# A change to a kernel

A Trainium2 kernel in raw Bass. Each change is traced through the code before it is run; then its result is given, and at the end why.

## The inputs

From the reference program:

~~~python
kernel_name = 'mk_cond_seq_d2_seqx_r8_5b48ae'
~~~

The reference program's inputs, by name, type and shape:

~~~text
x: float32 [32, 128, 128]
cond_1024: float32 [32, 128]
mask_BxSxSx11_ik0: int32 [32, 128, 128, 11]
L0_cond_W_mod: float32 [128, 768]
L0_cond_b_mod: float32 [768]
L0_cond_W_qkv: float32 [128, 3072]
L0_cond_W_out: float32 [1024, 128]
L0_cond_b_out: float32 [128]
L0_cond_W1: float32 [128, 512]
L0_cond_b1: float32 [512]
L0_cond_W2: float32 [512, 128]
L0_cond_b2: float32 [128]
L1_cond_W_self: float32 [128, 256]
L1_cond_b_self: float32 [128]
L1_cond_w_bias: float32 [11]
L1_cond_b_bias: float32 []
L1_cond_Wq: float32 [2, 128, 128]
L1_cond_bq: float32 [2, 128]
L1_cond_Wk: float32 [2, 128, 128]
L1_cond_bk: float32 [2, 128]
L1_cond_Wout: float32 [2, 16, 8, 128]
L1_cond_bout: float32 [2, 128]
~~~

## The kernel

This version passes the check below. Parts that the changes do not touch are left out, as marked.

~~~python
import numpy as np
import concourse.bass as bass
from concourse import mybir
from contextlib import ExitStack
B, T, D = 32, 128, 128
PAIRS = B // 2
HEADS, DH = 16, 64
INNER = HEADS * DH
CHUNKS = INNER // 128
MLP = 512
MCH = MLP // 128
EPS = 1e-5
# ... lines 13 to 20 left out
BM = 2 * NG
# ... lines 22 to 30 left out
class Programs:
    def __init__(self, sync=None, gpsimd=None, tensor=None, scalar=None, vector=None, **parts):
        self.sync, self.gpsimd, self.tensor, self.scalar, self.vector = sync, gpsimd, tensor, scalar, vector
        self.parts = parts
# ... lines 35 to 37 left out
def zero_wait(eng, s, value):
    if not isinstance(value, int) or value > 0:
        eng.wait_ge(s, value)
KEPT = 11
def setup_phase(nc, g, a, ctx):
    def sb(name, shape, dt=F32):
        return ctx.enter_context(nc.sbuf_tensor(name, shape, dt))
    def sem(name):
        return ctx.enter_context(nc.semaphore(name))
    cT = sb("cT_sb", [128, B])
# ... lines 48 to 57 left out
    col_ps = g.bank[0][:, 0:5 * B].rearrange("p (j b) -> p j b", j=5)
    row_ps = g.bank[1][0:B, 0:256].rearrange("p (j f) -> p j f", j=2)
    SPLIT = 512
    PARTS = 3 * INNER // SPLIT
    ORDER = (0, 2, 1, 3, 4, 5)
    cond_loaded = sem("cond_loaded")
    wmod_loaded = sem("wmod_loaded")
    wself_loaded = sem("wself_loaded")
    wqkv_loaded = [sem(f"wqkv_loaded{n}") for n in range(PARTS)]
    w1_loaded = sem("w1_loaded")
    small_loaded = sem("small_loaded")
    b_modT_loaded = sem("b_modT_loaded")
    rows_stored = sem("rows_stored")
    sig_exp = sem("sig_exp")
    silu_steps = sem("silu_steps")
    cols_ready = sem("cols_ready")
    rows_ready = sem("rows_ready")
    cols_saved = sem("cols_saved")
# ... lines 76 to 90 stand in the diff
        kept = [(g.w_out[:], a["w_out"].rearrange("(c p) f -> p c f", c=CHUNKS)),
                (g.b1T[:], a["b1T"]), (g.w2[:], a["w2"].rearrange("(c p) f -> p c f", c=MCH)),
                (g.gqk_w[:], a["gqkT"]), (g.gqk_b[:], a["gbT"]), (g.gout_w[:], a["w_goutT"]),
                (g.b_self[:], a["b_self"].partition_broadcast(128)),
                (g.b_gout[:], a["b_gout"].partition_broadcast(128)),
                (g.w_bias[:], a["w_bias"].partition_broadcast(128)),
                (g.b_bias[:], a["b_bias"].partition_broadcast(128)),
                (g.blockmask[:], a["blockmask"])]
        assert len(kept) == KEPT
        for dst, src in kept:
            sp.dma_start(dst, src).then_inc(g.kept_loaded, 16)
    def gpsimd(pool):
        pool.memset(g.ident[:], 0.0).then_inc(ident_steps, 1)
        pool.wait_ge(ident_steps, 1)
        pool.affine_select(out=g.ident[:], in_=g.ident[:], compare_op=ALU.not_equal, fill=1.0, base=0,
                           pattern=[[-1, 128]], channel_multiplier=1).then_inc(ident_steps, 1)
# ... lines 107 to 109 left out
        for dst, src in small:
            pool.dma_start(dst, src).then_inc(small_loaded, 16)
# ... lines 112 to 116 left out
    def scalar(act):
        act.wait_ge(cond_loaded, 16)
        act.activation(sigT[:], cT[:], ACT.Exp, scale=-1.0).then_inc(sig_exp, 1)
        for n in ORDER:
            act.wait_ge(wqkv_loaded[n], 16)
            cols = slice(n * SPLIT, (n + 1) * SPLIT)
            act.activation(g.wq_hi[:, cols], w_raw[:, cols], ACT.Copy,
                           scale=QSCALE if n < 2 else 1.0).then_inc(hi_ready, 1)
        act.wait_ge(w1_loaded, 16)
        act.activation(g.w1_hi[:], w1_raw[:], ACT.Copy).then_inc(hi_ready, 1)
    def make_silu(dve):
        dve.wait_ge(sig_exp, 1)
        dve.tensor_scalar(sigT[:], sigT[:], 1.0, None, ALU.add).then_inc(silu_steps, 1)
        dve.wait_ge(silu_steps, 1)
# ... lines 131 to 146 stand in the diff
        dve.tensor_copy(rows[:, 2, :], row_ps[:, 1, :]).then_inc(g.row_steps, 1)
        dve.wait_ge(g.row_steps, 2)
        dve.tensor_tensor(rows[:, 1, :], rows[:, 0, :], b_out[:], ALU.mult).then_inc(g.row_steps, 1)
    def split(dve, k):
        n = ORDER[k]
        cols = slice(n * SPLIT, (n + 1) * SPLIT)
        dve.wait_ge(hi_ready, k + 1)
        dve.scalar_tensor_tensor(out=g.wq_lo[:, cols], in0=w_raw[:, cols],
                                 scalar=QSCALE if n < 2 else 1.0,
                                 in1=g.wq_hi[:, cols].bitcast(F32),
                                 op0=ALU.mult, op1=ALU.subtract).then_inc(g.split_ready, 1)
    def split_w1(dve):
# ... lines 159 to 176 stand in the diff
    TS = T // PAIRS
    CELLS = BM + ROWCH * TS
    raw = g.early[:, 0:CELLS * L].bitcast(I32).rearrange("p (r l) -> p r l", l=L)
    val = g.early[:, CELLS * L:2 * CELLS * L].rearrange("p (r l) -> p r l", l=L)
    off = g.early[:, 0:PAIRS * BM]
    cells_loaded = sem("e_cells_loaded")
    cells_cast = sem("e_cells_cast")
    cells_summed = sem("e_cells_summed")
    cells_weighted = sem("e_cells_weighted")
    labels_summed = sem("e_labels_summed")
# ... lines 187 to 192 left out
    def sums_of(i, which):
        at = bass.ds(i * TS, TS) if not isinstance(i, int) else slice(i * TS, i * TS + TS)
        return g.sums[:, which].rearrange("p (j t) -> p j t", j=CELLS // TS)[:, :, at]
    def load(sp, i):
        toks = bass.ds(i * TS, TS) if not isinstance(i, int) else slice(i * TS, i * TS + TS)
        sp.dma_start(raw[:, 0:BM, :].rearrange("p r l -> p (r l)"),
                     adj_p[i][:, :, 0:NG, :].rearrange("b t m l -> t b (m l)")).then_inc(cells_loaded, 16)
        for c in range(ROWCH):
            dst = raw[:, BM + c * TS:BM + c * TS + TS, :].rearrange("p t l -> p (t l)")
            rows = g.adj[8 * c:8 * c + 8, 0:MAIN, toks, :] if c < 4 else g.adj[:, MAIN:NG, toks, :]
            sp.dma_start(dst, rows.rearrange("b m t l -> b m (t l)")).then_inc(cells_loaded, 16)
    def cast(act, i):
        act.wait_ge(cells_loaded, i * (16 * LOADS) + 16 * LOADS)
        zero_wait(act, labels_summed, i)
# ... lines 207 to 219 left out
    def turn_sums(pe):
        pe.wait_ge(labels_summed, PAIRS)
        for which in range(2):
            for c in range(ROWCH):
                last = pe.transpose(g.bank[which][:, c * T:c * T + T],
                                    g.sums[:, which, PAIRS * BM + c * T:PAIRS * BM + c * T + T], g.ident[:])
        last.then_inc(sums_turned, 1)
    def make_bias(dve):
        first = slice(0, PAIRS * BM)
# ... lines 229 to 233 left out
        dve.tensor_copy(g.sums[:, 0, first].rearrange("p (i j k) -> p i j k", i=PAIRS, k=TS),
                        off.rearrange("p (j i k) -> p i j k", i=PAIRS, k=TS)).then_inc(g.edges_made, 1)
    def make_turned_bias(dve):
        first = slice(0, PAIRS * BM)
        by_row = lambda t, m: t.rearrange("p (r m) -> p r m", m=m)
        from_rows = lambda bank: [(by_row(bank[:, 0:4 * T], MAIN), slice(0, MAIN)),
                                  (by_row(bank[:, 4 * T:5 * T], REST), slice(MAIN, NG))]
        dve.wait_ge(g.edges_made, 1)
        dve.wait_ge(sums_turned, 1)
        for src, at in from_rows(g.bank[0]):
# ... lines 244 to 246 left out
        for src, at in from_rows(g.bank[1]):
# ... lines 248 to 254 left out
def attention_phase(nc, g, ctx, setup, ffn, graph, edges):
    def sb(name, shape, dt=F32):
        return ctx.enter_context(nc.sbuf_tensor(name, shape, dt))
    def sem(name):
        return ctx.enter_context(nc.semaphore(name))
# ... lines 260 to 271 left out
    qk = g.wide[:].rearrange("p (c w b t) -> p c w b t", c=CHUNKS, w=2, b=2)
# ... lines 273 to 280 left out
    s_ps = [g.bank[n][:].rearrange("p (e j k) -> p e j k", e=2, j=4) for n in range(2)]
    t_ps = [g.bank[2][:, 512 * n:512 * n + 512] for n in range(2)]
    proj_ps = [g.bank[3][:, 512 * n:512 * n + 512] for n in range(2)]
# ... lines 284 to 295 left out
    proj_full = [sem(f"proj_full{n}") for n in range(2)]
    proj_saved = [sem(f"proj_saved{n}") for n in range(2)]
# ... lines 298 to 304 left out
    V1, XT, OUT, QK0, QK1, V0 = ((0, 1), 2, 3, (4, 5, 6, 7), (8, 9, 11, 12), (10, 13))
    TASKS = 14
    def in_body(i, k):
        if i < 0:
            return k not in V1 + (OUT,)
        if i == PAIRS:
            return k == OUT
        return k in V1 or (i > 0 if k == OUT else i < PAIRS - 1)
    def task_count(i, k):
        if not isinstance(i, int):
            return (i - 1) * (TASKS // 2) + task_count(1, k)
        done = [(j, t) for j in range(-1, i + 1) for t in range(k % 2, TASKS, 2) if in_body(j, t)]
        return sum(1 for task in done if task <= (i, k))
    def wait_saved(eng, i, k):
        eng.wait_ge(proj_saved[k % 2], task_count(i, k))
    def wait_bank(eng, i, k):
        zero_wait(eng, proj_saved[k % 2], task_count(i, k) - 1)
    def more(i, k):
# ... lines 323 to 329 stand in the diff
    def load_x(eng, i):
        eng.dma_start(x_in[:], g.x_p[i]).then_inc(x_loaded, 16)
    def load_residual(eng, i):
        for dst, src in ((x_gb, g.x_p[i]), (gate, g.rows_p[i][:, 0, :].partition_broadcast(128)),
                         (gate_b, g.rows_p[i][:, 1, :].partition_broadcast(128))):
            eng.dma_start(dst[:], src).then_inc(residual_loaded, 16)
    def sync(sp):
        def body(i):
            if more(i, 2):
                sp.wait_ge(xhat_ready, i * 2 + 4)
                load_x(sp, i + 2)
            if more(i, -1):
                wait_saved(sp, i, OUT)
                sp.dma_start(g.x1_p[i - 1], x1[:]).then_inc(x1_stored, 16)
                load_residual(sp, i)
# ... lines 345 to 350 stand in the diff
        load_x(sp, 1)
        setup.parts["wait_rows"](sp)
        load_residual(sp, 0)
        sp.wait_ge(g.split_ready, 6)
        edges.parts["load"](sp, 0)
        run_bodies(sp, body)
    def gpsimd(pool):
        def add_bias(i):
            pool.wait_ge(residual_loaded, i * 48 + 48)
            pool.tensor_tensor(x_gb[:], x_gb[:], gate_b[:], ALU.add).then_inc(x_gb_ready, 1)
        def rstd_of(i):
            pool.wait_ge(ln_stats_made, i * 4 + 4)
            pool.tensor_tensor(rstd[:], meanvar[:, :, 1], ln_const[:, 0], ALU.add).then_inc(ln_var_eps, 1)
            pool.wait_ge(ln_var_eps, i + 1)
            pool.tensor_tensor(rstd[:], rstd[:], ln_const[:, 1], ALU.pow).then_inc(ln_rstd_made, 1)
        def normalise(i, unit):
            par = unit % 2
            pool.wait_ge(rsum_ready, i * 4 + (unit + 1))
            for grp in range(2):
                heads = slice(4 * grp, 4 * grp + 4)
                pool.tensor_tensor(p[:, par, heads, :], p[:, par, heads, :],
                                   p_rsum[:, par, heads].unsqueeze(2).broadcast_to([128, 4, T]),
# ... lines 373 to 378 stand in the diff
                pool.wait_ge(x1_stored, i * 16)
            add_bias(i)
            normalise(i, 3)
            if more(i, 2):
                rstd_of(i + 2)
            if more(i, 1):
                normalise(i, 4)
        setup.gpsimd(pool)
        pool.memset(ln_const[:, 0], EPS).then_inc(ln_const_set, 1)
        pool.memset(ln_const[:, 1], -0.5).then_inc(ln_const_set, 1)
        pool.wait_ge(ln_const_set, 2)
        rstd_of(0)
# ... lines 391 to 397 stand in the diff
        wait_saved(pool, PAIRS, OUT)
        pool.dma_start(g.x1_p[PAIRS - 1], x1[:]).then_inc(g.x1_last_stored, 16)
    def tensor(pe):
        def turn_x(i):
            pe.wait_ge(xhat_ready, i * 2 + 4)
            wait_bank(pe, i, XT)
# ... lines 404 to 417 stand in the diff
            wait_bank(pe, i, k)
            cols = slice(2 * INNER + half * 512, 2 * INNER + half * 512 + 512)
            toks = slice(b * T, b * T + T)
            dst = proj_ps[k % 2]
            pe.matmul(dst, xT_hi[:, toks], g.wq_hi[:, cols], start=True, stop=False)
            pe.matmul(dst, xT_hi[:, toks], g.wq_lo[:, cols], start=False, stop=False)
            pe.matmul(dst, xT_lo[:, toks], g.wq_hi[:, cols], start=False,
                      stop=True).then_inc(proj_full[k % 2], 1)
        def scores(i, unit, qk_body, qk_tasks):
# ... lines 427 to 429 left out
            zero_wait(pe, exp_done, i * 32 + (unit - 1) * 8)
            for j in range(4):
                for e in range(2):
                    rows = slice(64 * e, 64 * e + 64)
                    c = 4 * half + j
                    last = pe.matmul(s_ps[par][:, e, j, :], qk[rows, c, 0, b, :], qk[rows, c, 1, b, :],
                                     start=True, stop=True)
            last.then_inc(scores_ready, 1)
        def turn_p(i, unit, grp):
# ... lines 439 to 441 left out
            for m in range(4):
                last = pe.transpose(t_ps[grp][:, m * T:m * T + T], p[:, par, 4 * grp + m, :], g.ident[:])
            last.then_inc(turn_full[grp], 1)
        def probs_v(i, unit):
# ... lines 446 to 448 left out
            else:
                wait_saved(pe, i - 1, V0[b])
            pe.wait_ge(turn_saved[0], i * 8 + (2 * unit + 2))
            pe.wait_ge(turn_saved[1], i * 4 + (unit + 2))
            for j in range(4):
                for e in range(2):
                    head = 8 * half + 2 * j + e
                    last = pe.matmul(t_ps[0][64 * e:64 * e + 64, j * T:j * T + T],
                                     v[:, b, head * DH:head * DH + DH], pT[:, 2 * j + e, :],
                                     start=True, stop=True)
# ... lines 459 to 464 stand in the diff
                    last = pe.matmul(proj_ps[1][:, b * D:b * D + D], oT[:, b, c, :], g.w_out[:, c, :],
                                     start=(c == 0), stop=(c == CHUNKS - 1))
            last.then_inc(proj_full[1], 1)
        def body(i):
            nxt = more(i, 1)
            scores(i, 2, i - 1, QK1)
            turn_p(i, 0, 0)
            turn_p(i, 0, 1)
            project_v(i, V1[0], 1, 0)
            project_v(i, V1[1], 1, 1)
            if nxt:
                turn_x(i)
            probs_v(i, 0)
            if more(i, -1):
                project_out(i)
            scores(i, 3, i - 1, QK1)
            turn_p(i, 1, 0)
            if nxt:
                pe.wait_ge(xT_split, i * 2 + 4)
                project_qk(i, QK0[0])
            turn_p(i, 1, 1)
            if nxt:
                for k in QK0[1:]:
                    project_qk(i, k)
            probs_v(i, 1)
            if nxt:
                project_qk(i, QK1[0])
                scores(i, 4, i, QK0)
            turn_p(i, 2, 0)
            turn_p(i, 2, 1)
            if nxt:
                project_qk(i, QK1[1])
                project_v(i, V0[0], 0, 0)
            probs_v(i, 2)
            if nxt:
                scores(i, 5, i, QK0)
            turn_p(i, 3, 0)
            if nxt:
                project_qk(i, QK1[2])
            turn_p(i, 3, 1)
            if nxt:
                project_qk(i, QK1[3])
                project_v(i, V0[1], 0, 1)
            probs_v(i, 3)
# ... lines 509 to 519 stand in the diff
        project_v(-1, V0[0], 0, 0)
        pe.wait_ge(g.row_steps, 2)
        scores(0, 1, -1, QK0)
# ... lines 523 to 530 stand in the diff
        def save(i, k, dst):
            act.wait_ge(proj_full[k % 2], task_count(i, k))
            act.activation(dst, proj_ps[k % 2], ACT.Copy).then_inc(proj_saved[k % 2], 1)
        def save_qk(i, k):
            c = (QK0 + QK1).index(k)
            save(i, k, qk[:, c].rearrange("p w b t -> p (w b t)"))
        def save_v(i, k, half, b):
            save(i, k, v[:, b, half * 512:half * 512 + 512])
        def save_turned(i, unit):
            act.wait_ge(turn_full[1], i * 4 + (unit + 1))
# ... lines 541 to 550 left out
        def body(i):
            nxt = more(i, 1)
            save_turned(i, 0)
            save_v(i, V1[0], 1, 0)
            save_v(i, V1[1], 1, 1)
            exps(i, 2, 0, 8)
            edges.parts["cast"](act, i)
            if nxt:
                save_qk(i, QK0[0])
            save_turned(i, 1)
            if nxt:
                save_qk(i, QK0[1])
            exps(i, 3, 0, 2)
            if nxt:
                save_qk(i, QK0[2])
            exps(i, 3, 2, 2)
            if nxt:
                save_qk(i, QK0[3])
            exps(i, 3, 4, 4)
            if nxt:
                save_qk(i, QK1[0])
            save_turned(i, 2)
            if nxt:
                save_qk(i, QK1[1])
                exps(i, 4, 0, 4)
                save_v(i, V0[0], 0, 0)
                exps(i, 4, 4, 4)
                save_qk(i, QK1[2])
            save_turned(i, 3)
            if not nxt:
                ffn.parts["load_gelu"](act)
            if nxt:
                exps(i, 5, 0, 2)
                save_qk(i, QK1[3])
                exps(i, 5, 2, 6)
                save_v(i, V0[1], 0, 1)
        setup.scalar(act)
# ... lines 588 to 598 stand in the diff
            dve.wait_ge(x_loaded, i * 16 + 16)
            for b in range(2):
                dve.bn_stats(stats[:, b, :], x_in[:, b, :]).then_inc(ln_stats_made, 1)
        def ln_aggregate():
            for b in range(2):
                dve.bn_aggr(meanvar[:, b, :], stats[:, b, :]).then_inc(ln_stats_made, 1)
        def ln_apply(i):
            dve.wait_ge(ln_rstd_made, i + 1)
            for b in range(2):
                dve.tensor_scalar(xhat[:, b, :], x_in[:, b, :], meanvar[:, b, 0:1], rstd[:, b:b + 1],
                                  ALU.subtract, ALU.mult).then_inc(xhat_ready, 1)
        def modulate(i):
            dve.tensor_copy(shsc[:], g.modT[:, bass.ds(i * 2 + 2, 2), 0:2]
                            if not isinstance(i, int) else g.modT[:, 2 * i + 2:2 * i + 4, 0:2]
                            ).then_inc(shsc_ready, 1)
            dve.wait_ge(shsc_ready, i + 2)
            dve.wait_ge(proj_full[0], task_count(i, XT))
            xT = proj_ps[0][:, 0:2 * T]
# ... lines 617 to 619 left out
            last.then_inc(proj_saved[0], 1)
# ... lines 621 to 624 left out
        def row_max(i, unit):
            par = unit % 2
            dve.wait_ge(scores_ready, i * 4 + (unit + 1))
            dve.tensor_reduce(out=neg_max[:, par, :].rearrange("p (e j) -> p e j", e=2), in_=s_ps[par],
                              op=ALU.max, axis=AX.X, negate=True).then_inc(max_ready, 1)
        def invert_sums(i, unit):
            par = unit % 2
            dve.wait_ge(exp_done, i * 32 + (8 * unit + 8))
            dve.reciprocal(p_rsum[:, par, :], p_sum[:, par, :]).then_inc(rsum_ready, 1)
# ... lines 634 to 641 left out
        def residual(i):
            flat = lambda t: t[:].rearrange("p b f -> p (b f)")
            dve.wait_ge(x_gb_ready, i)
            dve.wait_ge(proj_full[1], task_count(i, OUT))
            out = proj_ps[1][:, 0:2 * D]
            dve.tensor_tensor(out, out, flat(gate), ALU.mult).then_inc(gated, 1)
            dve.wait_ge(gated, i)
            dve.tensor_tensor(flat(x1), out, flat(x_gb), ALU.add).then_inc(proj_saved[1], 1)
        def body(i):
            nxt, second_next = more(i, 1), more(i, 2)
            row_max(i, 2)
            invert_sums(i, 1)
            save_turned(i, 0)
            if nxt:
                modulate(i)
            edges.parts["sum_cells"](dve, i)
            if more(i, -1):
                residual(i)
            save_oT(i, 0)
            invert_sums(i, 2)
            row_max(i, 3)
            save_turned(i, 1)
            edges.parts["sum_labels"](dve, i)
            save_oT(i, 1)
            if second_next:
                ln_moments(i + 2)
            invert_sums(i, 3)
            if nxt:
                row_max(i, 4)
            if second_next:
                dve.wait_ge(ln_stats_made, i * 4 + 10)
            save_turned(i, 2)
            if second_next:
                ln_aggregate()
            save_oT(i, 2)
            if not nxt:
                ffn.parts["moments_first"](dve)
            if nxt:
                row_max(i, 5)
                invert_sums(i, 4)
            save_turned(i, 3)
            if second_next:
                ln_apply(i + 2)
            save_oT(i, 3)
# ... lines 686 to 713 stand in the diff
        residual(PAIRS)
    return Programs(sync=sync, gpsimd=gpsimd, tensor=tensor, scalar=scalar, vector=vector)
def step_from(s, k):
    return Step(s.half + (s.par + k) // 2, (s.par + k) % 2)
def more(s, k):
    return not isinstance(s.n, int) or 0 <= s.n + k < PAIRS
def at(s, n):
    return isinstance(s.n, int) and s.n == n
def ffn_phase(nc, g, ctx, graph, edges):
    def sb(name, shape, dt=F32):
        return ctx.enter_context(nc.sbuf_tensor(name, shape, dt))
    def sem(name):
        return ctx.enter_context(nc.semaphore(name))
# ... lines 727 to 745 left out
    hid_ps = [g.bank[n][:].rearrange("p (c t) -> p c t", c=MCH) for n in range(2)]
    turn_ps = g.bank[2][:, 0:2 * T]
    back_ps = g.bank[2][:, 512:512 + 2 * D]
    out_ps = [g.bank[3][:, 512 * n:512 * n + 2 * T] for n in range(2)]
# ... lines 750 to 769 left out
    def run_bodies(eng, body, start_graph):
        for n in range(-1, 4):
            body(Step(n // 2, n % 2))
        with eng.Fori(2, PAIRS // 2 - 2) as r:
            body(Step(r, 0))
            body(Step(r, 1))
        for n in range(PAIRS - 4, PAIRS + 2):
            if n == PAIRS + 1 and start_graph:
                start_graph(eng)
            body(Step(n // 2, n % 2))
    def sync(sp):
        def load_x(s):
            sp.dma_start(x_in[:, s.par], g.x1_p[s.n]).then_inc(x_loaded[s.par], 16)
        def body(s):
            if more(s, 4):
                sp.wait_ge(xhat_ready, step_from(s, 2).n * 2 + 2)
                load_x(step_from(s, 4))
# ... lines 787 to 789 left out
        sp.wait_ge(g.x1_stored, (PAIRS - 1) * 16)
# ... lines 791 to 804 left out
        def body(s):
            if more(s, 2) and not at(s, -1):
                rstd_of(step_from(s, 2))
            if more(s, -2):
                store(step_from(s, -2))
                if more(s, 0):
                    load_res(s)
# ... lines 812 to 821 left out
    def tensor(pe):
        def turn(s):
            pe.wait_ge(xhat_ready, s.n * 2 + 2)
            zero_wait(pe, modulated, s.n)
            for b in range(2):
                last = pe.transpose(turn_ps[:, b * T:b * T + T], xhat[:, b, :], g.ident[:])
            last.then_inc(turned, 1)
        def hidden(s, first):
            if first == 0:
                pe.wait_ge(xT_split, s.n * 2 + 2)
            for c in range(first, first + 2):
                dst, cols = hid_ps[s.par][:, c, :], slice(c * 128, c * 128 + 128)
                pe.matmul(dst, g.w1_hi[:, cols], xT_hi[:], start=True, stop=False)
                pe.matmul(dst, g.w1_hi[:, cols], xT_lo[:], start=False, stop=False)
                last = pe.matmul(dst, g.w1_lo[:, cols], xT_hi[:], start=False, stop=True)
            last.then_inc(hid_full, 1)
        def output(s):
            pe.wait_ge(gelu_done, s.n * 4 + 4)
            zero_wait(pe, gated, s.n - 1)
# ... lines 841 to 844 left out
        def turn_back(s):
            pe.wait_ge(gated, s.n + 1)
            zero_wait(pe, x2_ready, s.n)
            for b in range(2):
                last = pe.transpose(back_ps[:, b * D:b * D + D], gatedT[:, b, :], g.ident[:])
            last.then_inc(turned_back, 1)
        def body(s):
            if more(s, 0):
                hidden(s, 0)
            if more(s, 1):
                turn(step_from(s, 1))
            if more(s, 0):
                hidden(s, 2)
            if at(s, PAIRS):
                output(step_from(s, -1))
                turn_back(step_from(s, -2))
                return
            if more(s, -2):
                turn_back(step_from(s, -2))
            if more(s, -1):
                output(step_from(s, -1))
        def start_graph(pe):
            pe.wait_ge(gated, PAIRS - 1)
            graph.parts["turn_first"](pe)
            pe.wait_ge(gelu_done, PAIRS * 4)
            edges.parts["turn_sums"](pe)
            graph.parts["features_first"](pe)
        run_bodies(pe, body, start_graph)
    def load_table(act, func, inc):
        act.wait_ge(g.kept_loaded, KEPT * 16)
        act.activation(table_seen[:], g.b1T[:, 0:1], func).then_inc(inc, 1)
    def scalar(act):
# ... lines 877 to 881 left out
        def modulate(s):
            act.wait_ge(mod_cols_ready, s.n + 1)
            act.wait_ge(turned, s.n + 1)
            zero_wait(act, xT_split, s.n * 2)
# ... lines 886 to 889 left out
        def gate(s):
            act.wait_ge(gate_cols_ready, s.n + 1)
            act.wait_ge(out_full, s.n + 1)
            zero_wait(act, turned_back, s.n)
# ... lines 894 to 897 left out
        def body(s):
            if more(s, 0):
                gelu(s, 0)
            if more(s, 1):
                modulate(step_from(s, 1))
            if more(s, 0):
                gelu(s, 2)
            if at(s, PAIRS - 1):
                load_table(act, ACT.Exp, tables_loaded)
            if more(s, -1):
                gate(step_from(s, -1))
        run_bodies(act, body, graph.parts["save_first"])
    def vector(dve, part=None):
# ... lines 911 to 923 left out
        def copy_cols(dst, s, ready):
            at = bass.ds(s.n * 2, 2) if not isinstance(s.n, int) else slice(2 * s.n, 2 * s.n + 2)
            dve.tensor_copy(dst[:, s.par], g.modT[:, at, :]).then_inc(ready, 1)
        def split(s):
            flat = xT[:].rearrange("p b t -> p (b t)")
            dve.wait_ge(modulated, s.n + 1)
            zero_wait(dve, hid_full, s.n * 2)
# ... lines 931 to 933 left out
        def residual(s):
            flat = lambda t: t[:, s.par].rearrange("p b f -> p (b f)")
            dve.wait_ge(res_loaded[s.par], s.half * 16 + 16)
            zero_wait(dve, x2_stored[s.par], s.half * 16)
            dve.wait_ge(turned_back, s.n + 1)
            dve.tensor_tensor(flat(x2), back_ps, flat(x_res), ALU.add).then_inc(x2_ready, 1)
        def body(s):
            if more(s, 2) and not at(s, -1):
                moments(step_from(s, 2))
            if more(s, 1) and not at(s, -1):
                copy_cols(mod_cols, step_from(s, 1), mod_cols_ready)
            if more(s, -1):
                copy_cols(gate_cols, step_from(s, -1), gate_cols_ready)
            if more(s, -2):
                residual(step_from(s, -2))
            if more(s, 1):
                split(step_from(s, 1))
            if more(s, 2):
                normalise(step_from(s, 2))
        if part == "moments":
            moments(Step(0, 0))
            return
        if part == "normalise":
# ... lines 957 to 960 left out
        run_bodies(dve, body, graph.parts["self_first"])
# ... lines 962 to 965 left out
def graph_phase(nc, g, ctx, edges):
    def sb(name, shape, dt=F32):
        return ctx.enter_context(nc.sbuf_tensor(name, shape, dt))
    def sem(name):
        return ctx.enter_context(nc.semaphore(name))
    def sems(name):
        return [sem(f"{name}{n}") for n in range(2)]
    HC = 128 // NG
# ... lines 974 to 1002 left out
    aff_ps = [g.bank[n][:].rearrange("p (d c) -> p d c", d=2)[:, :, 0:HM]
              .rearrange("p d (h m) -> p d h m", h=GH) for n in range(2)]
    out_ps = [g.bank[n][:, 0:2 * GH * GW].rearrange("p (d h v) -> p d h v", d=2, h=GH) for n in range(2)]
    wT_ps = [g.bank[2][:, 512 * n:512 * n + GCH * T] for n in range(2)]
    misc_ps = [g.bank[3][:, 512 * (1 - n):512 * (1 - n) + 512] for n in range(2)]
# ... lines 1008 to 1031 left out
    K, XT, Q, SELF, V, SELFT = (0, 1, 2, 3, (4, 6), 5)
    PER_PAIR = (4, 3)
    def task_count(s, k):
        return s.n * PER_PAIR[k % 2] + (k // 2 + 1)
    def wait_saved(eng, s, k):
        eng.wait_ge(misc_saved[k % 2], task_count(s, k))
    def wait_full(eng, s, k):
        eng.wait_ge(misc_full[k % 2], task_count(s, k))
        return misc_ps[k % 2], misc_saved[k % 2]
    def wait_free(eng, s, k):
        zero_wait(eng, misc_saved[k % 2], task_count(s, k) - 1)
        return misc_ps[k % 2], misc_full[k % 2]
    def run_bodies(eng, body, start=-1):
        for n in range(start, 4):
            body(Step(n // 2, n % 2))
        with eng.Fori(2, PAIRS // 2 - 2) as r:
            body(Step(r, 0))
            body(Step(r, 1))
        for n in range(PAIRS - 4, PAIRS + 1):
# ... lines 1051 to 1054 left out
    def bias_at(s, b):
        at = s.n * BM + b * NG
        return slice(at, at + NG) if isinstance(s.n, int) else bass.ds(at, NG)
    def mask_values(pool):
        pool.memset(v_mask[:], 1.0).then_inc(mask_steps, 1)
        pool.wait_ge(mask_steps, 1)
        steps = 1
        for c in range(GCH):
            heads = min(HC, GH - c * HC)
            part = v_mask[:, c * HC:c * HC + heads, :]
            for base, mult, step_h in ((0, 1, -NG), (NG - 1, -1, NG)):
                pool.affine_select(out=part, in_=part, compare_op=ALU.is_ge, fill=0.0, base=base,
                                   pattern=[[step_h, heads], [0, GD]], channel_multiplier=mult
                                   ).then_inc(mask_steps, 1)
                steps += 1
                pool.wait_ge(mask_steps, steps)
    def set_constants(dve):
        dve.wait_ge(g.kept_loaded, KEPT * 16)
# ... lines 1073 to 1079 left out
    def sync(sp):
# ... lines 1081 to 1084 left out
        def body(s):
            if more(s, 4):
                done = step_from(s, 2)
                sp.wait_ge(self_add_ready, done.n * 2 + 2)
                load(step_from(s, 4))
# ... lines 1090 to 1092 left out
        for n in range(2):
            sp.wait_ge(g.x2_stored[n], PAIRS // 2 * 16)
        body(Step(-1, 0))
        run_bodies(sp, body)
    def gpsimd(pool):
# ... lines 1098 to 1110 left out
        def add_output_bias(s):
            zero_wait(pool, o_added, s.n * 2 - 2)
# ... lines 1113 to 1120 left out
        def body(s):
            if more(s, 1):
                block_keys(step_from(s, 1), 0)
                block_keys(step_from(s, 1), 1)
            if more(s, -1):
                sum_outputs(step_from(s, -1))
            if more(s, 1):
                add_output_bias(step_from(s, 1))
            if more(s, -1):
                store(step_from(s, -1))
                if more(s, 1):
                    load_res(step_from(s, 1))
# ... lines 1133 to 1138 left out
        for n in range(2):
            pool.wait_ge(y_stored[n], PAIRS // 2 * 16)
    def tensor(pe, part=None):
        def turn_x(s):
            pe.wait_ge(x_loaded[s.par], s.half * 16 + 16)
            bank, full = wait_free(pe, s, XT)
            for b in range(2):
                last = pe.transpose(bank[:, b * T:b * T + T], x_in[:, s.par, b, :], g.ident[:])
            last.then_inc(full, 1)
        def self_features(s):
            bank, full = wait_free(pe, s, SELF)
            for b in range(2):
                last = pe.matmul(bank[:, b * D:b * D + D], xT[:, b * T:b * T + T], g.w_self[:, 0, :],
                                 start=True, stop=True)
            last.then_inc(full, 1)
        def turn_self(s):
            bank, full = wait_free(pe, s, SELFT)
            for b in range(2):
                last = pe.transpose(bank[:, b * T:b * T + T], self_nat[:, s.par, b, :], g.ident[:])
            last.then_inc(full, 1)
        def keys(s):
            wait_saved(pe, s, SELFT)
            bank, full = wait_free(pe, s, K)
            for d in range(2):
                last = pe.matmul(bank[:, d * BM:d * BM + BM], g.gqk_w[:, 2 + d, :],
                                 selfT[:, :, 0:NG], start=True, stop=True)
            last.then_inc(full, 1)
        def queries(s):
            bank, full = wait_free(pe, s, Q)
            for d in range(2):
                last = pe.matmul(bank[:, d * 2 * T:d * 2 * T + 2 * T], g.gqk_w[:, d, :],
                                 selfT[:].rearrange("p b t -> p (b t)"), start=True, stop=True)
            last.then_inc(full, 1)
        def values(s, b):
            pe.wait_ge(kv6_ready, s.n + 1)
            bank, full = wait_free(pe, s, V[b])
            pe.matmul(bank[0:KC, 0:2 * GH * GD], kvT6[:, b].rearrange("p h m -> p (h m)"),
                      g.gout_w[:].rearrange("p d v -> p (d v)"), start=True, stop=True).then_inc(full, 1)
        def affinity(s, b):
# ... lines 1178 to 1180 left out
            zero_wait(pe, o_ready, unit_count(s, b) - 2)
# ... lines 1182 to 1185 left out
        def turn_w(s, b):
            pe.wait_ge(exp_done, unit_count(s, b))
            for d in range(2):
                zero_wait(pe, wT_saved[d], unit_count(s, b) - 1)
                flat = w[:, b, d].rearrange("p h m -> p (h m)")
                for c in range(GCH):
                    rows = min(KC, HM - c * KC)
                    last = pe.transpose(wT_ps[d][0:rows, c * T:c * T + T], flat[:, c * KC:c * KC + rows],
                                        g.ident[:])
                last.then_inc(wT_full[d], 1)
        def weights_v(s, b):
            wait_saved(pe, s, V[b])
            for d in range(2):
                pe.wait_ge(wT_saved[d], unit_count(s, b))
                for c in range(GCH):
                    rows = min(KC, HM - c * KC)
                    heads = slice(c * HC, c * HC + rows // NG)
# ... lines 1203 to 1207 left out
        def body(s):
            here, nxt, second = more(s, 0), more(s, 1), more(s, 2)
            if nxt:
                keys(step_from(s, 1))
            if here:
                turn_w(s, 0)
                affinity(s, 1)
            if nxt:
                queries(step_from(s, 1))
            if second:
                turn_x(step_from(s, 2))
            if here:
                weights_v(s, 0)
            if nxt:
                values(step_from(s, 1), 0)
            if second:
                self_features(step_from(s, 2))
            if here:
                turn_w(s, 1)
            if nxt:
                affinity(step_from(s, 1), 0)
                values(step_from(s, 1), 1)
            if second:
                turn_self(step_from(s, 2))
            if here:
                weights_v(s, 1)
        if part == "turn":
            turn_x(zero)
            return
        if part == "features":
# ... lines 1238 to 1242 left out
    def scalar(act, first=False):
# ... lines 1244 to 1259 left out
        def save_k(s):
            zero_wait(act, k_block_ready, s.n * 2)
# ... lines 1262 to 1279 left out
        def body(s):
            here, nxt, second = more(s, 0), more(s, 1), more(s, 2)
            if nxt:
                save_k(step_from(s, 1))
            if here:
                save_wT(s, 0)
            if nxt:
                copy_keys(step_from(s, 1))
            if nxt:
                save_q(step_from(s, 1))
            if second:
                save_xT(step_from(s, 2))
            if here:
                weights(s, 1)
            if here:
                save_wT(s, 1)
            if second:
                save_selfT(step_from(s, 2))
            if nxt:
                weights(step_from(s, 1), 0)
# ... lines 1300 to 1305 left out
    def vector(dve, first=False):
# ... lines 1307 to 1319 left out
        def save_self(s):
            dve.wait_ge(self_add_ready, s.n * 2 + 2)
            zero_wait(dve, self_b_ready, s.n - 1)
# ... lines 1323 to 1325 left out
        def save_v(s, b):
            src, saved = wait_full(dve, s, V[b])
            dve.tensor_tensor(v_block[:, s.par, b, :, :, 0:GD],
                              src[0:KC, 0:2 * GH * GD].rearrange("p (d h v) -> p d h v", d=2, h=GH),
                              v_mask[:].unsqueeze(1).broadcast_to([KC, 2, GH, GD]), ALU.mult).then_inc(saved, 1)
# ... lines 1331 to 1343 left out
        def invert_sums(s, b):
            dve.wait_ge(out_full, unit_count(s, b))
            dve.reciprocal(r_sum[:, b], out_ps[b][:, :, :, GD]).then_inc(r_sum_ready, 1)
# ... lines 1347 to 1351 left out
        def finish(s):
            dve.wait_ge(o_added, s.n * 2 + 2)
            dve.wait_ge(res_loaded[s.par], s.half * 16 + 16)
            zero_wait(dve, y_stored[s.par], s.half * 16)
# ... lines 1356 to 1358 left out
        def body(s):
            here, nxt, second = more(s, 0), more(s, 1), more(s, 2)
            if more(s, -1):
                invert_sums(step_from(s, -1), 1)
                save_out(step_from(s, -1), 1)
            if here:
                add_bias(s, 1)
                shift_scores(s, 1)
            if second:
                sum_rows(step_from(s, 2))
            if here:
                invert_sums(s, 0)
            if nxt:
                save_v(step_from(s, 1), 0)
            if second:
                find_nonzero(step_from(s, 2))
            if here:
                save_out(s, 0)
            if second:
                add_self_terms(step_from(s, 2))
                save_self(step_from(s, 2))
            if nxt:
                add_bias(step_from(s, 1), 0)
                save_v(step_from(s, 1), 1)
                shift_scores(step_from(s, 1), 0)
            if more(s, -1):
                finish(step_from(s, -1))
        if first:
# ... lines 1387 to 1389 left out
            edges.parts["make_bias"](dve)
            save_self(zero)
            edges.parts["make_turned_bias"](dve)
# ... lines 1393 to 1395 left out
    return Programs(sync=sync, gpsimd=gpsimd, tensor=tensor, scalar=scalar, vector=vector, mask_values=mask_values,
                    set_constants=set_constants,
                    turn_first=lambda pe: tensor(pe, "turn"), features_first=lambda pe: tensor(pe, "features"),
                    save_first=lambda act: scalar(act, True), self_first=lambda dve: vector(dve, True))
def build(nc, a):
    with ExitStack() as ctx:
        def sb(name, shape, dt=F32):
            return ctx.enter_context(nc.sbuf_tensor(name, shape, dt))
# ... lines 1404 to 1412 left out
        g.ident = sb("ident", [128, 128])
        g.modT = sb("modT", [128, B, COLS])
        g.wq_hi = sb("w_qkv_hi", [128, 3 * INNER], F32R)
# ... lines 1416 to 1430 left out
        g.kept_loaded = ctx.enter_context(nc.semaphore("kept_loaded"))
        g.row_steps = ctx.enter_context(nc.semaphore("row_steps"))
        g.split_ready = ctx.enter_context(nc.semaphore("split_ready"))
# ... lines 1434 to 1437 left out
        g.sums = sb("edge_sums", [128, 2, PAIRS * BM + ROWCH * T])
        g.edges_made = ctx.enter_context(nc.semaphore("edges_made"))
        g.wide = sb("wide", [128, CHUNKS * 2 * 2 * T])
        g.bank = [ctx.enter_context(nc.psum_tensor(f"banks{n}", [128, 1024], F32)) for n in range(4)]
        setup = setup_phase(nc, g, a, ctx)
# ... lines 1443 to 1445 left out
        attention = attention_phase(nc, g, ctx, setup, ffn, graph, edges)
# ... lines 1447 to 1472 left out
def kernel(**inputs):
# ... lines 1474 to 1481 left out
    laid = {
        "x": t["x"], "cT": t["cond_1024"].T, "mask": t["mask_BxSxSx11_ik0"],
# ... lines 1484 to 1505 left out
~~~

## The check

Each version is built for the chip and then run in the instruction-level simulator with its race detector on. The run must end, and the outputs must be finite and agree with the reference within bounds. A version can fail by a data race, a semaphore race, a deadlock, NaN or inf, wrong values, a read of memory that it has not written, or a refusal by the build. The simulator fills memory that was never written with NaN and refuses most reads of bytes that still belong to an earlier tile. The race detector takes semaphore waits and drains, with what follows from them, as order. Queue order serves between TensorE's matmuls and transposes, except in the row-tile case below; on another engine it does not order a compute instruction's write after an earlier compute instruction's read, whatever the distance. It also counts as data races, when nothing orders them, two engines on one PSUM bank and 32-partition quadrant, reads included; two matmuls from different row tiles of one tiling mode into one bank and quadrant; and two Pool instructions in which different Q7 cores both read or both write the same 16 partitions, the cores being counted from each operand's start partition. A wait on an engine's compute instruction covers its earlier compute instructions. Most reads of SBUF or PSUM bytes last written under another tensor's name are refused, padding included.

## Change 1, to the kernel above

~~~diff
--- before.py
+++ after.py
@@ -76,15 +76,17 @@
     hi_ready = sem("hi_ready")
     ident_steps = sem("ident_steps")
     COL_OF = (0, 1, 3, 4, 5)
+    WARM = 16
     ROW_OF = 2
+    def load_condition(sp):
+        sp.dma_start(cT[:], a["cT"]).then_inc(cond_loaded, 16)
     def sync(sp):
-        sp.dma_start(cT[:], a["cT"]).then_inc(cond_loaded, 16)
         sp.dma_start(w_mod[:], a["w_mod"].rearrange("p (j f) -> p j f", j=6)).then_inc(wmod_loaded, 16)
         sp.dma_start(b_modT[:], a["b_modT"]).then_inc(b_modT_loaded, 16)
         for n in ORDER:
             sp.dma_start(w_raw[:, n * SPLIT:(n + 1) * SPLIT],
                          a["w_qkv"][:, n * SPLIT:(n + 1) * SPLIT]).then_inc(wqkv_loaded[n], 16)
-            if n == 0:
+            if n == ORDER[2]:
                 sp.dma_start(g.w_self[:],
                              a["w_selfT"].rearrange("(j p) f -> p j f", j=2)).then_inc(wself_loaded, 16)
         sp.dma_start(w1_raw[:], a["w1"]).then_inc(w1_loaded, 16)
@@ -131,16 +133,18 @@
         dve.reciprocal(siluT[:], sigT[:]).then_inc(silu_steps, 1)
         dve.wait_ge(silu_steps, 2)
         dve.tensor_tensor(siluT[:], siluT[:], cT[:], ALU.mult).then_inc(silu_steps, 1)
-    def save_columns(dve):
+    def save_columns(dve, part):
         dve.wait_ge(cols_ready, 1)
         dve.wait_ge(b_modT_loaded, 16)
-        for n, j in enumerate(COL_OF):
+        for n, j in list(enumerate(COL_OF))[part]:
             last = dve.tensor_scalar(g.modT[:, :, n], col_ps[:, n, :], b_modT[:, j:j + 1],
                                      float(n in (1, 3)), ALU.add, ALU.add)
         last.then_inc(cols_saved, 1)
+    def wait_first_columns(dve):
         dve.wait_ge(cols_saved, 1)
     def save_rows(dve):
         dve.wait_ge(small_loaded, 16 * 3)
+        dve.wait_ge(cols_saved, 2)
         dve.tensor_scalar(g.modT[:, :, 5], g.modT[:, :, 4], b2T[:], None, ALU.mult)
         dve.wait_ge(rows_ready, 1)
         dve.tensor_tensor(rows[:, 0, :], row_ps[:, 0, :], b_gate[:], ALU.add).then_inc(g.row_steps, 1)
@@ -159,18 +163,27 @@
         dve.wait_ge(hi_ready, PARTS + 1)
         dve.tensor_tensor(g.w1_lo[:], w1_raw[:], g.w1_hi[:].bitcast(F32), ALU.subtract).then_inc(g.split_ready, 1)
     def tensor(pe):
+        pe.wait_ge(ident_steps, 2)
+        for n in range(WARM):
+            pe.matmul(g.bank[2][:, 0:128], g.ident[:], g.ident[:], start=True, stop=True)
         pe.wait_ge(silu_steps, 3)
         pe.wait_ge(wmod_loaded, 16)
         for n, j in enumerate(COL_OF):
             last = pe.matmul(col_ps[:, n, :], w_mod[:, j, :], siluT[:], start=True, stop=True)
         last.then_inc(cols_ready, 1)
+    def make_rows(pe):
         pe.matmul(row_ps[:, 0, :], siluT[:], w_mod[:, ROW_OF, :], start=True, stop=True)
         pe.wait_ge(wself_loaded, 16)
         pe.matmul(row_ps[:, 1, :], cT[:], g.w_self[:, 1, :], start=True, stop=True).then_inc(rows_ready, 1)
-        pe.wait_ge(ident_steps, 2)
+    def wait_high(pe, steps):
+        pe.wait_ge(hi_ready, steps)
+    def wait_columns(pe):
+        pe.wait_ge(cols_saved, 2)
     return Programs(sync=sync, gpsimd=gpsimd, tensor=tensor, scalar=scalar, store_rows=store_rows, wait_rows=wait_rows,
                     make_silu=make_silu, save_columns=save_columns, save_rows=save_rows, split=split,
-                    split_w1=split_w1)
+                    split_w1=split_w1, make_rows=make_rows,
+                    wait_columns=wait_columns, wait_high=wait_high, wait_first_columns=wait_first_columns,
+                    load_condition=load_condition)
 def edge_phase(nc, g, ctx):
     def sem(name):
         return ctx.enter_context(nc.semaphore(name))
@@ -323,7 +336,8 @@
         return not isinstance(i, int) or 0 <= i + k < PAIRS
     def run_bodies(eng, body):
         body(0)
-        with eng.Fori(1, PAIRS - 2) as i:
+        body(1)
+        with eng.Fori(2, PAIRS - 2) as i:
             body(i)
         body(PAIRS - 2)
         body(PAIRS - 1)
@@ -345,6 +359,7 @@
             if more(i, 1):
                 edges.parts["wait_raw_free"](sp, i + 1)
                 edges.parts["load"](sp, i + 1)
+        setup.parts["load_condition"](sp)
         load_x(sp, 0)
         setup.sync(sp)
         sp.wait_ge(xhat_ready, 2)
@@ -373,6 +388,8 @@
                                    ALU.mult).then_inc(p_ready, 1)
         def body(i):
             normalise(i, 1)
+            if isinstance(i, int) and i == 0:
+                pool.wait_ge(g.kept_loaded, KEPT * 16)
             edges.parts["weigh"](pool, i)
             normalise(i, 2)
             if more(i, -1):
@@ -391,7 +408,6 @@
         rstd_of(1)
         setup.parts["store_rows"](pool)
         normalise(0, 0)
-        pool.wait_ge(g.kept_loaded, KEPT * 16)
         run_bodies(pool, body)
         ffn.parts["rstd_first"](pool)
         graph.parts["mask_values"](pool)
@@ -404,14 +420,17 @@
             for b in range(2):
                 last = pe.transpose(proj_ps[0][:, b * T:b * T + T], xhat[:, b, :], g.ident[:])
             last.then_inc(proj_full[0], 1)
-        def project_qk(i, k):
+        def project_qk(i, k, split_steps=(0, 0)):
             c = (QK0 + QK1).index(k)
             wait_bank(pe, i, k)
             for which in range(2):
                 dst = proj_ps[k % 2][:, which * 256:which * 256 + 256]
                 cols = slice(which * INNER + c * 128, which * INNER + c * 128 + 128)
+                if split_steps[which]:
+                    setup.parts["wait_high"](pe, split_steps[which])
                 pe.matmul(dst, g.wq_hi[:, cols], xT_hi[:], start=True, stop=False)
                 pe.matmul(dst, g.wq_hi[:, cols], xT_lo[:], start=False, stop=False)
+                zero_wait(pe, g.split_ready, split_steps[which])
                 last = pe.matmul(dst, g.wq_lo[:, cols], xT_hi[:], start=False, stop=True)
             last.then_inc(proj_full[k % 2], 1)
         def project_v(i, k, half, b):
@@ -459,6 +478,9 @@
             last.then_inc(turn_full[0], 1)
         def project_out(i):
             wait_bank(pe, i, OUT)
+            if isinstance(i, int) and i == 1:
+                pe.wait_ge(g.kept_loaded, KEPT * 16)
+                pe.wait_ge(g.split_ready, 7)
             pe.wait_ge(turn_saved[0], i * 8 + 1)
             for b in range(2):
                 for c in range(CHUNKS):
@@ -509,11 +531,12 @@
         setup.tensor(pe)
         turn_x(-1)
         pe.wait_ge(xT_split, 2)
-        pe.wait_ge(g.split_ready, 2)
-        for k in QK0:
+        project_qk(-1, QK0[0], split_steps=(1, 2))
+        for k in QK0[1:]:
             project_qk(-1, k)
-        pe.wait_ge(g.split_ready, 4)
-        project_qk(-1, QK1[0])
+        setup.parts["make_rows"](pe)
+        project_qk(-1, QK1[0], split_steps=(3, 4))
+        setup.parts["wait_columns"](pe)
         scores(0, 0, -1, QK0)
         project_qk(-1, QK1[1])
         pe.wait_ge(g.split_ready, 5)
@@ -523,8 +546,6 @@
         project_qk(-1, QK1[2])
         project_qk(-1, QK1[3])
         project_v(-1, V0[1], 0, 1)
-        pe.wait_ge(g.kept_loaded, KEPT * 16)
-        pe.wait_ge(g.split_ready, 7)
         run_bodies(pe, body)
         project_out(PAIRS)
     def scalar(act):
@@ -588,11 +609,8 @@
         for k in QK0 + QK1[:2]:
             save_qk(-1, k)
         exps(0, 0, 0, 8)
-        save_v(-1, V0[0], 0, 0)
-        save_qk(-1, QK1[2])
         save_qk(-1, QK1[3])
         exps(0, 1, 0, 8)
-        save_v(-1, V0[1], 0, 1)
         run_bodies(act, body)
     def vector(dve):
         def ln_moments(i):
@@ -686,28 +704,37 @@
         for n in range(2):
             dve.memset(neg_max[:], 0.0).then_inc(turn_saved[n], 1)
             dve.wait_ge(turn_saved[n], 1)
+        def save_first(k, dst):
+            dve.wait_ge(proj_full[k % 2], task_count(-1, k))
+            dve.tensor_copy(dst, proj_ps[k % 2]).then_inc(proj_saved[k % 2], 1)
         part = setup.parts
         part["make_silu"](dve)
         ln_moments(0)
         dve.wait_ge(ln_stats_made, 2)
         ln_aggregate()
         ln_apply(0)
-        part["save_columns"](dve)
-        part["split"](dve, 0)
+        part["save_columns"](dve, slice(0, 2))
+        part["wait_first_columns"](dve)
         modulate(-1)
-        for k in range(1, 4):
+        for k in range(2):
+            part["split"](dve, k)
+        part["save_columns"](dve, slice(2, 5))
+        for k in range(2, 4):
             part["split"](dve, k)
         part["save_rows"](dve)
         part["split"](dve, 4)
         ln_moments(1)
+        row_max(0, 0)
         dve.wait_ge(ln_stats_made, 6)
         ln_aggregate()
+        save_first(V0[0], v[:, 0, 0:512])
         part["split"](dve, 5)
+        row_max(0, 1)
+        save_first(QK1[2], qk[:, (QK0 + QK1).index(QK1[2])].rearrange("p w b t -> p (w b t)"))
+        invert_sums(0, 0)
+        ln_apply(1)
+        save_first(V0[1], v[:, 1, 0:512])
         part["split_w1"](dve)
-        row_max(0, 0)
-        ln_apply(1)
-        row_max(0, 1)
-        invert_sums(0, 0)
         run_bodies(dve, body)
         ffn.parts["normalise_first"](dve)
         graph.parts["set_constants"](dve)
~~~

### Trace

1. Hunks in order.
   - Setup: adds `WARM = 16`; `load_condition` takes the `cT` DMA; the `g.w_self` load moves behind part `ORDER[2]`.
   - `save_columns(dve, part)` runs in two parts, `wait_first_columns` is split off, and `save_rows` gains `wait_ge(cols_saved, 2)`.
   - `setup.tensor`: waits `ident_steps` first and adds 16 matmuls into `g.bank[2][:, 0:128]`. The row matmuls move to `make_rows`; `wait_high` and `wait_columns` are new.
   - `run_bodies` peels `body(1)`.
   - Sync calls `load_condition` first.
   - Pool's `kept_loaded` wait moves into body 0.
   - `project_qk` gains `split_steps` (`hi_ready`, `g.split_ready`).
   - `project_out` at i = 1 takes the `kept_loaded` and `split_ready` 7 waits.
   - The PE prologue is rewritten; ACT drops three saves; DVE takes them as `save_first` and is reordered.

2. Warm matmuls. Operands are `g.ident`, written by Pool's memset and `affine_select`; `pe.wait_ge(ident_steps, 2)` precedes them. The output is 128 fp32 columns, inside one bank. Sixteen rewrites of one region come from TensorE alone with a full 128-row tile. The next users of `g.bank[2]` are PE transposes in `turn_p`, in queue order, and readers wait on `turn_full`. The Trainium skill's PSUM page says MATMULs start and complete in program order. Nothing reads the warm values. Closed.

3. Are the column values ready for `modulate(-1)`? Part `slice(0, 2)` writes `modT` columns 0 and 1 and its last op raises `cols_saved` to 1. `wait_first_columns` waits 1 on DVE, covering both ops, and `modulate` reads `0:2`. Part `slice(2, 5)` raises it to 2, and `save_rows` waits 2 before reading `modT[:, :, 4]`. Closed by `dve.wait_ge(cols_saved, 1)` for `modulate(-1)` and by `dve.wait_ge(cols_saved, 2)` for `save_rows`.

4. Does late reading of `col_ps` (bank[0]) meet a PE write? Between `cols_ready` and `scores(0, 0)`, the PE writes `proj_ps` (bank[3]) and `row_ps` (bank[1]). `setup.parts["wait_columns"](pe)` requires 2 before `scores(0, 0)` writes `s_ps[0]`. Closed.

5. `row_ps` in bank[1]. `make_rows` writes both halves after the four QK0 tasks; DVE reads after `rows_ready` 1. `scores(0, 1)` writes `s_ps[1]` behind `pe.wait_ge(g.row_steps, 2)`, and step 2 follows the read of `row_ps[:, 1]`. `siluT` and `cT` are covered by the PE's `silu_steps` 3. The storage of `w_mod` is in lines left out. If it shares `g.early`, the edge load waits `split_ready` 6, and `split(5)` follows `save_rows`, which waited for `rows_ready`. No printed line puts `w_mod` under `g.wide`.

6. `split_steps`. `ORDER = (0, 2, 1, 3, 4, 5)`, so steps 1..6 of both counters mean parts 0, 2, 1, 3, 4, 5.
   - QK0[0], c = 0: columns 0:128 are part 0 (step 1) and 1024:1152 are part 2 (step 2). `(1, 2)` fits.
   - QK0[1:], c = 1..3: the same parts.
   - QK1[0], c = 4: 512:640 is part 1 (step 3) and 1536:1664 is part 3 (step 4). `(3, 4)` fits.
   - `V0` uses columns 2048:2560, part 4, behind the kept wait for 5.

   Hi matmuls wait `hi_ready` and the lo matmul waits `split_ready`. Closed.

7. Who now orders `V1` on part 5? `project_v(0, V1[0], 1, 0)` reads `wq_lo[:, 2560:3072]`, written by `split(5)`. The old wait for 7 before `run_bodies` is gone from there. Parity counts in body -1: even tasks 2, 4, 6, 8, 10, 12 count 1..6; odd tasks 5, 7, 9, 11, 13 count 1..5. `project_v(-1, V0[1], 0, 1)` is task 13, and `wait_bank` needs `proj_saved[1]` >= 4, which is task 11's save. Task 11 is `save_first(QK1[2], ...)` on DVE, issued after `part["split"](dve, 5)`. A wait on that save covers the earlier split, and DVE itself waited `hi_ready` 6, so `wq_hi` is covered too. Closed by that `wait_bank`.

8. Are `proj_saved` increments from two engines ordered? `proj_saved[0]`: DVE 1, ACT 2, 3, 4, DVE 5 (task 10), ACT 6 (task 12). `proj_saved[1]`: ACT 1..3, DVE 4 and 5. Each save waits `proj_full` of its own count, and the PE issues that task only after the previous count. At most one increment is possible at a time, so no semaphore race. The destinations match the removed saves: `v[:, 0, 0:512]`, the `QK1[2]` slot of `qk`, `v[:, 1, 0:512]`. `probs_v` waits `V0[b]` through the same semaphore. DVE may read PSUM and write SBUF.

9. Can the prologue lock? DVE: split 0, 1, columns, split 2, 3, rows, split 4, moments(1), row_max(0,0), aggregate, save 10, split 5, row_max(0,1), save 11, invert, `ln_apply(1)`, save 13, split_w1. PE: QK0, rows, task 8, `scores(0,0)`, 9, 10, `scores(0,1)`, 11, 12, 13.
   - `save_rows` needs `make_rows`, which needs `modulate(-1)`, splits 1 and 2, ACT saves and `wself_loaded`.
   - `row_max(0,0)` needs task 8, hence split 4, already issued.
   - Task 10 needs split 5 counted, i.e. `split(dve, 4)`, already issued before `row_max(0,0)`.
   - `row_max(0,1)` needs `scores(0,1)`, which needs `row_steps` 2, already past, and no save of 10.
   - Task 12 needs save 10; task 13 needs save 11. Both precede save 13 on DVE.
   - ACT: six saves, `exps(0,0)` on row_max 1, save 12, `exps(0,1)` on row_max 2. `invert_sums(0,0)` needs only exps(0,0), and row_max 2 comes before it.
   - `ln_apply(1)` needs Pool's `rstd_of(1)` on stats count 8, which the aggregate supplies.

   No cycle.

10. DVE write-after-read. bn_stats(1) overwrites `stats` read by the first `bn_aggr` pair. `ln_apply(0)` waited `ln_rstd_made` 1, which Pool raises after `ln_stats_made` 4. `ln_apply(1)` overwrites `xhat` after `modulate(-1)` waited `proj_full[0]` for the transposes. The WAR on `neg_max[:, 0]` at `row_max(0, 2)` goes through `exp_done` 8 on the PE. Closed.

11. Moved waits. `project_out` first runs at i = 1, since `more(0, -1)` is false. Body 1 is now a Python int, so `i == 1` fires, and `g.w_out` is behind `kept_loaded`. `split_w1` precedes DVE's `run_bodies`, so 7 arrives. Pool waits `kept_loaded` at i = 0 before `weigh`. Does DVE's `sum_cells` lose an order on a kept tensor through the PE? Its lines are left out, so nothing printed shows such a read. `sum_labels` has `cells_weighted` behind Pool's wait by name, also unprinted.

12. Peeling. Trips are 0, 1, then 2..13, then 14, 15, on every engine of the phase. A register i uses `(i - 1) * 7 + task_count(1, k)`; at i = 2, k = 0 this is 7 above body 1's, matching seven tasks per parity. Slices take the int branch at i = 1. Closed.

13. Loads. `cT` is issued first and `cond_loaded` reaches 16 as before. `g.w_self` goes out after the third part, and `make_rows` waits `wself_loaded`. No later DMA on that path waits on it in a loop.

14. Weighing. No fault followed from the printed lines. The riskiest access is the `V1` read of part 5 after the removal of the wait for 7; task 13's `wait_bank` on task 11's DVE save closes it. What remains open is the unprinted aliasing of `w_mod` and the unprinted edge sums. The forecast is a pass.

Verdict before the run: it passes the check (chance of passing: 85 in 100).

### Result

The version passed the check. It also gave the right result on a Trainium2 chip.

## Why change 1 passed

A near version failed with a data race:

~~~text
RaceCondition: Single-core race (core 0)
READ(w_qkv_hi) without proper synchronization with prior op WRITE(w_qkv_hi) which is Activation instruction #2, but this READ is only synchronized with Activation instructions through #1.
Prior Instruction I-3208 : ACT Activation wait:S[wqkv_loaded0]>=16 out=[dt.float32r@w_qkv_hi_set:[[3072, 128], [1, 512]]] in=[dt.float32@early_set:[[3072, 128], [1, 512]], 0, 0.125, 0] func=ActivationFunctionType.Copy  update:S[hi_ready]++1
[cut]
~~~

From that version to this one:

~~~diff
--- before.py
+++ after.py
@@ -176,4 +176,6 @@
         pe.wait_ge(wself_loaded, 16)
         pe.matmul(row_ps[:, 1, :], cT[:], g.w_self[:, 1, :], start=True, stop=True).then_inc(rows_ready, 1)
+    def wait_high(pe, steps):
+        pe.wait_ge(hi_ready, steps)
     def wait_columns(pe):
         pe.wait_ge(cols_saved, 2)
@@ -181,5 +183,5 @@
                     make_silu=make_silu, save_columns=save_columns, save_rows=save_rows, split=split,
                     split_w1=split_w1, make_rows=make_rows,
-                    wait_columns=wait_columns, wait_first_columns=wait_first_columns,
+                    wait_columns=wait_columns, wait_high=wait_high, wait_first_columns=wait_first_columns,
                     load_condition=load_condition)
 def edge_phase(nc, g, ctx):
@@ -425,4 +427,6 @@
                 dst = proj_ps[k % 2][:, which * 256:which * 256 + 256]
                 cols = slice(which * INNER + c * 128, which * INNER + c * 128 + 128)
+                if split_steps[which]:
+                    setup.parts["wait_high"](pe, split_steps[which])
                 pe.matmul(dst, g.wq_hi[:, cols], xT_hi[:], start=True, stop=False)
                 pe.matmul(dst, g.wq_hi[:, cols], xT_lo[:], start=False, stop=False)
~~~

The easiest place to break was the first `project_qk(-1, QK0[0], split_steps=(1, 2))`. The kernel before the change waited `g.split_ready` 2 before any QK0 matmul. DVE raises that only after `dve.wait_ge(hi_ready, k + 1)`, so the wait also covered ACT's writes of `g.wq_hi`. The change moves the `split_ready` wait down to the `wq_lo` matmul, so the two `wq_hi` matmuls above it need an order of their own. `setup.parts["wait_high"](pe, split_steps[which])` gives it: part 0 is ACT's `hi_ready` step 1, part 2 step 2, part 1 step 3, part 3 step 4, by `ORDER = (0, 2, 1, 3, 4, 5)`.

The near version lacks exactly that wait. Its message names a READ of `w_qkv_hi` synchronized only through Activation instruction #1, while the write is #2, the ACT Copy on `wqkv_loaded0` that raises `hi_ready`. #1 fits the `sigT` Exp, which reaches the PE through `sig_exp` and `silu_steps`. The reader is cut from the message; likely it is the first `g.wq_hi[:, cols]` matmul of `QK0[0]`. The deciding rule is in the message: a cross-engine read needs a wait that covers the write. The engines run unsynchronized, as the Trainium skill's overview states.

The trace in hindsight. The forecast was right. Step 6 decided it: parts and steps match, and "Hi matmuls wait `hi_ready`" is the line the near version lacked. Step 7 closes the other removed wait soundly: task 11 is the fourth odd save, and it follows `split(5)`. Step 12's "Trips are 0, 1, then 2..13" holds: the code has `Fori(2, PAIRS - 2)` with PAIRS 16, so the loop runs 2..13, and 14 and 15 follow. Steps 5 and 11 rested on left-out lines: the storage of `w_mod` and the edge sums. The pass settles both for the checker; the chip run gave the right result too.

To carry over: when a wait on a later stage's semaphore is moved below some of the reads it guarded, check that each read left above it is still behind a wait that covers its producer, directly or through a later instruction; here the high-part matmuls needed `hi_ready` once the `split_ready` wait moved to the low-part matmul.
